# A change to a kernel

A Trainium2 kernel in raw Bass. Each change is traced through the code before it is run; then its result is given, and at the end why.

## The inputs

The reference program's inputs, by name, type and shape:

~~~text
L0_attn_x: float32 [2, 1024, 256]
L0_attn_slope_rate: float32 [16, 1, 1]
L0_attn_W_qkvu: float32 [1024, 256]
L0_attn_W_out: float32 [256, 256]
L0_ffn_wg: float32 [8, 256]
L0_ffn_sh_gate: float32 [512, 256]
L0_ffn_sh_up: float32 [512, 256]
L0_ffn_sh_down: float32 [256, 512]
L0_ffn_ex_gate: float32 [8, 512, 256]
L0_ffn_ex_up: float32 [8, 512, 256]
L0_ffn_ex_down: float32 [8, 256, 512]
L0_c: float32 [2, 256]
L0_wmod: float32 [256, 1536]
~~~

## The kernel

This version passes the check below. Parts that the changes do not touch are left out, as marked.

~~~python
import numpy as np
from contextlib import ExitStack
import concourse.bass as bass
from concourse import mybir
P = 128
B, S, D = 2, 1024, 256
KD = D // P
NH, DH = 16, 16
HP = P // DH
NT = B * S // P
NC = S // P
NE, FF, NSH = 8, 512, 8
KF = FF // P
TOP = 2
PIECE = KD * FF
NPIECE = 3
SLOT = 2 * NPIECE * PIECE
SHARED_AT = NE * SLOT + 4 * NH * P
NG = TOP * NT + NE - 1
ROW = 2 * D
LN_EPS, RMS_EPS = 1e-5, 1e-6
GT = 4
NA = 9
NF = NT + NG
N_IT = NT + 5
GN = GT * P
NV = 2 * (D + DH)
HALF = 2 * (3 * KD * GN) + 2 * GT * NV
RING = (5, 4, 7, 6)
COPIES = NH + 7
PASSES = ((0, 0), (0, 1), (1, 0))
def build(nc, t):
    f32, bf16, i32, u32 = mybir.dt.float32, mybir.dt.bfloat16, mybir.dt.int32, mybir.dt.uint32
    ALU, ACT, AX = mybir.AluOpType, mybir.ActivationFunctionType, mybir.AxisListType
    ctx = ExitStack()
    with ctx:
        def sb(name, shape, dt=f32):
            return ctx.enter_context(nc.sbuf_tensor(name, shape, dt))
        def sem(name):
            return ctx.enter_context(nc.semaphore(name))
        wx = sb("wx", [P, SHARED_AT + SLOT], bf16)
        att = wx[:, 0:SHARED_AT].bitcast(f32)
        at = [0]
        def in_att(n):
            at[0] += n
            return att[:, at[0] - n:at[0]]
        q_hl, k_hl, ufeat, vz = [], [], [], []
        for _ in range(2):
            for hl in (q_hl, k_hl):
                hl.append(in_att(2 * KD * GN).bitcast(bf16).rearrange("p (i a k n) -> p i a k n", i=2, a=2, k=KD))
            ufeat.append(in_att(2 * KD * GN).rearrange("p (i k n) -> p i k n", i=2, k=KD))
            vz.append(in_att(2 * GT * NV).rearrange("p (t n) -> p t n", t=2 * GT))
        assert at[0] == 2 * HALF
        shared_pool = in_att(NT * D)
        h_hl = shared_pool.bitcast(bf16).rearrange("p (i a k n) -> p i a k n", i=4, a=2, k=KD)
        weighted = [shared_pool[:, i * NH * P:(i + 1) * NH * P] for i in range(2)]
        decay = in_att(NH * P).rearrange("p (s n) -> p s n", s=NH)
        masked_state = in_att(4 * D).rearrange("p (b x k n) -> p b x k n", b=B, x=2, k=KD)
        state = in_att(2 * D).rearrange("p (b k n) -> p b k n", b=B, k=KD)
        wqkvu = ufeat[1].rearrange("p i k n -> p (i k n)").rearrange("p (k n) -> p k n", k=KD)
        xres = sb("xres", [P, NT, D])
        h2s = sb("h2s", [P, NT, ROW], bf16)
        w_parts = sb("w_hl", [P, KD * 4 * D])
        w_hl = w_parts[:].bitcast(bf16).rearrange("p (a k n) -> p a k n", a=2, k=KD)
        woutg = sb("woutg", [P, B, KD, D])
        kept = sb("kept", [P, KEPT])
        kept_at = dict(zip(KEPT_PARTS, np.cumsum([0, *KEPT_PARTS.values()]).tolist()))
        def keep(name):
            return kept[:, kept_at[name]:kept_at[name] + KEPT_PARTS[name]]
        ident, ones, rev, parcol, iota, tile_at, eidx, eslot = (keep(n) for n in ("ident", "ones", "rev", "parcol", "iota", "tile_at", "eidx", "eslot"))
        dest_parts = keep("dest_parts").rearrange("p (a m) -> p a m", a=2)
        headm = keep("headm").rearrange("p (k n) -> p k n", k=KD)
        wg = keep("wg").rearrange("p (k n) -> p k n", k=KD)
        identb = sb("identb", [P, P], bf16)
        cT = sb("cT", [P, KD, B])
        cs = sb("cs", [P, KD, B])
        modc = sb("modc", [P, 2, KD, B])
        modr = sb("modr", [P, B, 4, D])
        dq = sb("dq", [P, KD, P])
        dk = sb("dk", [P, NH, DH])
        st1 = sb("st1", [P, NT, 6])
        mv1 = sb("mv1", [P, NT, 2])
        rs1 = sb("rs1", [P, 3, NT])
        st2 = sb("st2", [P, 2, 6])
        mv2 = sb("mv2", [P, 2, 2])
        rs2 = sb("rs2", [P, 2, 6])
        logit = sb("logit", [P, NT, NE])
        early_rows = h2s[:].rearrange("p t d -> p (t d)").bitcast(f32)
        wmod = early_rows[:, 0:KD * 6 * D].rearrange("p (k n) -> p k n", k=KD)
        wout = early_rows[:, KD * 6 * D:KD * 7 * D].rearrange("p (k n) -> p k n", k=KD)
        epst = sb("epst", [P, 2])
        silu_back = sb("silu_back", [P, 1])
        tmp = sb("tmp", [P, 11 * 2 * D + D + 4])
        used = [0]
        def carve(n, dt=f32):
            words = n if dt == f32 else n // 2
            used[0] += words
            return tmp[:, used[0] - words:used[0]] if dt == f32 else tmp[:, used[0] - words:used[0]].bitcast(dt)
        def two_t():
            return carve(2 * D).rearrange("p (a k n) -> p a k n", a=2, k=KD)
        xn = tmp[:, 0:2 * GT * D].rearrange("p (a n) -> p a n", a=2 * GT)
        whole = tmp[:, 2564:2564 + 4 * GN].rearrange("p (j n) -> p j n", j=4)
        carve(2 * D + 4)
        qz = carve(4 * D * 2, bf16).rearrange("p (x a k r n) -> p x a k r n", x=2, a=2, k=KD, r=2)
        qdec = two_t()
        kdec = carve(2 * D).rearrange("p (a n) -> p a n", a=2)
        assert used[0] == 2564
        sq, yfeat = two_t(), two_t()
        xn2 = carve(2 * D).rearrange("p (a n) -> p a n", a=2)
        h2 = carve(2 * D).rearrange("p (a n) -> p a n", a=2)
        h2T = two_t()
        lag = carve(P)
        tabs = carve(P + 3 + NH + KD)
        minus, minus_left = tabs[:, 0:P + 1], tabs[:, P + 1:P + 2]
        slr, slc, slots_slope = (tabs[:, P + 2:P + 2 + NH], tabs[:, P + 2 + NH:P + 2 + NH + KD],
                                 tabs[0:NH, P + 2 + NH + KD:P + 3 + NH + KD])
        decay_row = state[0:NH, 0].rearrange("p k n -> p (k n)")[:, 0:2 * P - 1]
        idle_operand = state[:, 1].rearrange("p k n -> p (k n)").bitcast(bf16)
        at_rows = [slice(32 * a, 32 * a + B) for a in range(2)]
        modrow = masked_state.rearrange("p b x k n -> p (b x k n)")[:, 0:2 * D].rearrange("p (c n) -> p c n", c=2)
        sgn, mag = masked_state.rearrange("p b x k n -> p (b x k n)")[:, 2 * D:4 * D].rearrange("p (c n) -> p c n", c=2)[:, 0], state[:, 0].rearrange("p k n -> p (k n)")
        def at_tmp(word, n, dt=f32):
            return tmp[:, word:word + n] if dt == f32 else tmp[:, word:word + n].bitcast(dt)
        xT = [at_tmp(i * D, D, bf16) for i in range(2)]
        sg = [at_tmp(516, FF), at_tmp(1540, FF)]
        hf = [at_tmp(1028, FF), at_tmp(5128, FF)]
        hs = [at_tmp(2052, FF, bf16), at_tmp(2564, FF, bf16)]
        xg = [at_tmp(3076 + i * (D + TOP), D + TOP, u32) for i in range(2)]
        yb = [at_tmp(3592 + i * D, D) for i in range(2)]
        hsT = [at_tmp(4104 + i * FF, FF, bf16) for i in range(2)]
        mark_low = [woutg[:].rearrange("p b k n -> p (b k n)").bitcast(bf16).rearrange("p (n m) -> p n m", n=NT),
                    w_parts[:, 0:NT * P // 2].bitcast(bf16).rearrange("p (n m) -> p n m", n=NT)]
        mark_tile = at_tmp(3076, TOP * NT * NG // 2, bf16).rearrange("p (m j) -> p m j", j=NG)
        marked = at_tmp(3076 + TOP * NT * NG // 2, TOP * NT * NG, bf16).rearrange("p (m a j) -> p m a j", a=2, j=NG)
        gates = [woutg[:].rearrange("p b k n -> p (b k n)")[:, i * D:(i + 1) * D] for i in range(2)]
        summed_in = att[:, 0:NT * D].rearrange("p (t n) -> p t n", t=NT)
        shared_out = h2s[:].rearrange("p t d -> p (t d)").bitcast(f32).rearrange("p (t d) -> p t d", t=NT)
        def home(x, q):
            at_ = x * SLOT + 2 * q * PIECE
            return wx[:, at_:at_ + 2 * PIECE].bitcast(f32)
        early_stage = att[:, 0:NPIECE * PIECE]
        rt = w_parts[:]
        rused = [0]
        def route(n, dt=f32):
            rused[0] += n
            a = rt[:, rused[0] - n:rused[0]]
            return a if dt == f32 else a.bitcast(dt)
        def route3(dt=f32):
            return route(NT * NE, dt).rearrange("p (t e) -> p t e", t=NT)
        eq, pick, rest, pos = (route3() for _ in range(4))
        m12 = route(TOP * NT * NE).rearrange("p (c t e) -> p c t e", c=TOP, t=NT)
        sel = route(TOP * NT * NE).rearrange("p (c t e) -> p c t e", c=TOP, t=NT)
        mx, f1, mx2, f2, behind, e2, den = (route(NT) for _ in range(7))
        w12 = route(TOP * NT).rearrange("p (t a) -> p t a", a=TOP)
        w1 = route(NT)
        picked = route(NT * NE // 2).bitcast(bf16)
        slots = route(TOP * NT)
        slots_i, place, first = (route(TOP * NT, i32) for _ in range(3))
        dest, empty, low_part, batch, other = (route(NG) for _ in range(5))
        late_i = route(NG, i32)
        of_slots = dk[:].rearrange("p h d -> p (h d)")
        second, slot_w = of_slots[:, 0:NG], of_slots[:, NG:2 * NG]
        place_i, none_i, dst_i = (of_slots[:, i * NG:(i + 1) * NG].bitcast(u32) for i in range(2, 5))
        tiles, tiles_end, base = (route(NE) for _ in range(3))
        left, whole_tiles = (route(NE, i32) for _ in range(2))
        gej = at_tmp(5640, NG * NE // 2, bf16)[0:1].rearrange("p (j e) -> p j e", j=NG)
        by_rank = at_tmp(4948, NG * NE // 2, bf16)[0:1].rearrange("p (j e) -> p j e", j=NG)
        spare = at_tmp(5640 + NG * NE // 2, NG)
        slot_f, need_f = route(NG), route(NG)
        need_of = route(NG, i32)[0:1]
        key, rank = route(NE), route(NE)
        ahead, turn_of = (route(NE * NE).rearrange("p (a b) -> p a b", a=NE) for _ in range(2))
        tiles_ahead = rest.rearrange("p t e -> p (t e)")[:, 0:NE * NE].rearrange("p (a b) -> p a b", a=NE)
        order_f = route(NE + 1)
        assert rused[0] <= KD * 4 * D
        order = sb("order", [1, NE + 1], i32)
        slot_of = sb("slot_of", [1, NG], i32)
        src_i = sb("src_i", [P, NG], u32)
        ustrict = sb("ustrict", [P, P], bf16)
        onesb = sb("onesb", [P, P], bf16)
        ps = ctx.enter_context(nc.psum_tensor("ps", [P, 8, 512], f32))
        def half(bank, at, n=P):
            return ps[:, bank, at:at + n]
        names = ("decay_tables_loaded lag_loaded ident_loaded u_weights_loaded decay_zeros decay_row_made decay_stored decay_loaded "
                 "idle_zeroed c_exp c_one c_inverse qkvu_loaded wout_loaded c_loaded tables_loaded wmod_cols_loaded wmod_rows_loaded "
                 "values_zeroed late_values_zeroed first_whole first_u_taken tables_made c_silu eps_set decays_made key_decay_made "
                 "woutg_made mod_cols mod_products mod_rows_taken mod_rows_stored mod_rows mod_sign mod_size mod_small "
                 "ln1_stats ln1_moments ln1_root ln1_inverse ln1_shift ln1_rows ln1_turned inputs_high part_low "
                 "projected u_taken v_taken qk_whole qk_high qkvu_high qkvu_low "
                 "q_masked q_summed q_decayed k_turned k_decayed scores weighted values_added "
                 "kv_product state_made state_masked state_decayed squares y_gated "
                 "out_product rms_root rms_inverse x1_made ln2_stats ln2_moments ln2_root ln2_inverse "
                 "ln2_shift ln2_rows h2_scaled h2_made h2_high h2_low h2_turned h2_taken logit_product "
                 "logits_taken counts_loaded expert_high expert_low "
                 "shared_loaded shared_high shared_low routing routing_exp ranks rows_found "
                 "low_marked tile_marked marks_weighted rows_turned rows_taken shared_rows_taken gate_product "
                 "up_product gate_silu inner_made inner_high inner_low inner_turned inner_taken "
                 "weight_made down_product shared_taken result_made gate_weighted gate_scaled x1_stored weights_stored rows_added "
                 "base_weighted last_weighted summed out_stored").split()
        s = {n: sem("s_" + n) for n in names}
        s_xg = [sem(f"s_xg{i}") for i in range(2)]
        s_x = [sem(f"s_xin{g}") for g in range(NT // GT)]
        s_rows = [sem(f"s_rows{i}") for i in range(NT // 4)]
        s_sum = [sem(f"s_sum{i}") for i in range(6)]
        s_ld = [sem(f"s_ld{q}") for q in range(NPIECE)]
        TURN_BANKS = ((0, 1), (2, 3))
        KT_BANK, OUT_BANK, O_BANK, H_BANK = 5, 4, 6, 7
        ROW_BANK, GATE_BANKS, UP_BANKS, DOWN_BANKS, FREE_BANK = 0, (1, 3), (2, 5), (6, 4), 7
        block = ctx.enter_context(nc.Block())
        def wait(eng, name, value):
            if not isinstance(value, int) or value > 0:
                eng.wait_ge(s[name] if isinstance(name, str) else name, value)
        def token_group(i):
            return i // B + NT // GT // B * (i % B)
        def tile_of(n):
            c, b = n // B, n % B
            return c + NC * b, b, B * (c // GT) + b, c % GT
        def group_start(n):
            return (n // B) % GT == 0
        WHOLE = {}
        for kind, i in (("h", 0), ("h", 1), ("qk", 0), ("h", 2), ("qk", 1), ("h", 3), ("qk", 2), ("qk", 3)):
            for j in range(KD if kind == "h" else 2 * KD):
                WHOLE[kind, i, j] = len(WHOLE)
        def low_of(kind, i, j):
            return WHOLE[kind, i, j] + 1
        def zeros_beside(x, par):
            at_ = (DH, D)[par]
            return vz[x][:, :, at_:at_ + D].rearrange("p t (g z) -> p t g z", z=2 * DH)[:, :, :, 0:DH]
        def mine(n, last=NT):
            return 0 <= n < last
        NSTATE = NT - B
        def attention_over(e):
            e.wait_ge(s["logits_taken"], NT)
            e.wait_ge(s["h2_low"], NT)
            e.wait_ge(s["h2_high"], NT)
            e.wait_ge(s["h2_turned"], NT)
            e.wait_ge(s["x1_made"], NT)
        def routed(f):
            return NA <= f < NA + NG
        def shared_of(f):
            return f if f < NA else f - NG
        def is_tile(f):
            return 0 <= f < NF
        def inner_free(e, f):
            if routed(f - 2):
                wait(e, "inner_turned", f - 2 - NA + 1)
            else:
                wait(e, "down_product", f - 1)
        def down_free(e, f):
            if routed(f - 2):
                wait(e, "result_made", f - 1 - NA)
            elif f - 2 < NA:
                wait(e, "shared_taken", f - 1)
            else:
                wait(e, "last_weighted", shared_of(f - 2) + 1 - NA)
        def weights(part, low):
            return low * NPIECE * PIECE + part * PIECE
        PIECES_AT = {5: ((0, 0),), 6: ((0, 1), (0, 2))}
        PIECES_AT.update({NA - 1 + 4 * (x - 1) + q: ((x, q),) for x in range(1, NE) for q in range(NPIECE)})
        ROUTING_AT = {4: 19, 5: 7, 6: 2, 7: 14, 8: 4}
        RANK_AT, MARK_AT, FIND_AT, EXP_AT = 4, 5, 7, 5
        RT_PICKED, RT_BEHIND, RT_PLACED, RT_ORDER, RT_WEIGHTS, RT_SLOTS, RT_FLAGS = 12, 13, 24, 31, 36, 49, 52
        SUMS_AT = {NF - 2: ((12, 13), (5, 6), (13, 14)), NF - 1: ((0, 4), (6, 7)), NF: ((8, 12), (4, 5), (14, 15)),
                   NF + 1: ((7, 8),), NF + 2: ((15, 16),)}
        SUM_ORDER = [part for f in SUMS_AT for part in SUMS_AT[f]]
        SUM_LOADS = ((12, 14), (4, 6), (0, 4), (6, 8), (8, 12), (14, 16))
        def taken(e, f):
            if routed(f):
                wait(e, "rows_taken", f - NA + 1)
            elif f >= 0:
                wait(e, "shared_rows_taken", shared_of(f) + 1)
        @block.sync
        def _(e):
            xin = t["x"].rearrange("(t p) d -> p t d", p=P)
            def load_x(i):
                g = token_group(i)
                e.dma_start(xres[:, GT * g:GT * (g + 1), :], xin[:, GT * g:GT * (g + 1), :]).then_inc(s_x[i], 16)
            load_x(0)
            e.dma_start(wmod[:, :, 0:2 * D], t["wmod"][:, :, 0:2 * D]).then_inc(s["wmod_cols_loaded"], 16)
            e.dma_start(ident, t["kept"][:, 0:P]).then_inc(s["ident_loaded"], 16)
            e.dma_start(wqkvu[:, :, 3 * D:4 * D], t["wqkvu"][:, :, 3 * D:4 * D]).then_inc(s["u_weights_loaded"], 16)
            load_x(1)
            e.dma_start(wqkvu[:, :, 0:3 * D], t["wqkvu"][:, :, 0:3 * D]).then_inc(s["qkvu_loaded"], 16)
            load_x(2)
            load_x(3)
            e.dma_start(kept[:, P:KEPT], t["kept"][:, P:KEPT]).then_inc(s["tables_loaded"], 16)
            e.dma_start(lag, t["lag"]).then_inc(s["lag_loaded"], 16)
            e.dma_start(spare, t["spare"]).then_inc(s["counts_loaded"], 16)
            e.dma_start(wmod[:, :, 2 * D:6 * D], t["wmod"][:, :, 2 * D:6 * D]).then_inc(s["wmod_rows_loaded"], 16)
            e.dma_start(wout, t["wout"]).then_inc(s["wout_loaded"], 16)
            e.wait_ge(s["decay_zeros"], 1)
            e.wait_ge(s["decay_row_made"], 1)
            e.dma_start(t["decay_rows"].rearrange("c h m -> h c m")[:, :, 0:2 * P - 1],
                        decay_row.unsqueeze(1).to_broadcast([NH, COPIES, 2 * P - 1])).then_inc(s["decay_stored"], 16)
            e.wait_ge(s["decay_stored"], 16)
            pitch = NH * 2 * P
            for a in range(NH):
                e.dma_start(decay[8 * a:8 * a + 8], bass.AP(t["decay_rows"].tensor, P - 1 + a * (pitch - 8),
                                                            [[pitch - 1, 8], [2 * P, NH], [1, P]])).then_inc(s["decay_loaded"], 16)
            e.wait_ge(s["mod_small"], 4)
            for a in range(2):
                e.dma_start(t["mod"][:, 2 * a * D:2 * (a + 1) * D], modrow[at_rows[a]].rearrange("p c n -> p (c n)")).then_inc(s["mod_rows_stored"], 16)
            e.wait_ge(s["mod_rows_stored"], 32)
            e.dma_start(modr[:].rearrange("p b j n -> p b (j n)"),
                        t["mod"].unsqueeze(0).to_broadcast([P, B, 4 * D])).then_inc(s["mod_rows"], 16)
            first = NT // 2
            e.wait_ge(s["k_turned"], first)
            e.wait_ge(s["kv_product"], first)
            e.wait_ge(s["q_masked"], B * first)
            e.wait_ge(s["q_summed"], first - B)
            e.wait_ge(s["scores"], first)
            e.wait_ge(s["values_added"], first)
            e.wait_ge(s["y_gated"], first)
            for q in range(NPIECE):
                e.dma_start(early_stage[:, q * PIECE:(q + 1) * PIECE], t["wexp"][NSH, :, q, :]).then_inc(s["shared_loaded"], 16)
            def load_expert(n, x):
                for q in range(NPIECE):
                    wait(e, s_ld[q], 16 * n)
                    e.dma_start(home(x, q), t["wexp"][x, :, q, :]).then_inc(s_ld[q], 16)
            load_expert(0, 1)
            load_expert(1, 2)
            def store_x1(first, last):
                e.wait_ge(s["x1_made"], last)
                for b in range(B):
                    tiles_ = slice(first // B + NC * b, last // B + NC * b)
                    e.dma_start(t["sums"][0:B * S, :].rearrange("(t p) d -> p t d", p=P)[:, tiles_, :], xres[:, tiles_, :]).then_inc(s["x1_stored"], 16)
            store_x1(0, 8)
            e.dma_start(t["sums"][B * S:B * S + P, :], xres[:, 0, :]).then_inc(s["x1_stored"], 16)
            store_x1(8, 12)
            e.wait_ge(s["kv_product"], NSTATE)
            e.wait_ge(s["state_made"], NSTATE)
            e.wait_ge(s["state_masked"], NSTATE)
            e.wait_ge(s["q_summed"], NT - B)
            e.wait_ge(s["y_gated"], NT)
            e.wait_ge(s["values_added"], NT)
            e.wait_ge(s["scores"], NT)
            for x in range(3, NE):
                load_expert(x - 1, x)
            e.wait_ge(s["shared_low"], NPIECE)
            load_expert(NE - 1, 0)
            store_x1(12, NT)
            e.wait_ge(s["routing"], RT_WEIGHTS)
            e.dma_start(t["h2rows"][:, D:].rearrange("(t p) d -> p t d", p=P), w12.bitcast(u32)).then_inc(s["weights_stored"], 16)
            e.wait_ge(s["rows_added"], 16 * NG)
            e.wait_ge(s["down_product"], NA + NG)
            rows_of = t["sums"][0:B * S, :].rearrange("(t p) d -> p t d", p=P)
            out_of = t["out"].rearrange("(t p) d -> p t d", p=P)
            for i, (first, last) in enumerate(SUM_LOADS):
                e.dma_start(summed_in[:, first:last], rows_of[:, first:last, :]).then_inc(s_sum[i], 16)
            for i, (first, last) in enumerate(SUM_ORDER):
                e.wait_ge(s["summed"], i + 1)
                e.dma_start(out_of[:, first:last, :], summed_in[:, first:last]).then_inc(s["out_stored"], 16)
            e.wait_ge(s["out_stored"], 16 * len(SUM_ORDER))
        @block.gpsimd
        def _(e):
            for par in range(2):
                e.memset(zeros_beside(0, par), 0.0).then_inc(s["values_zeroed"], 1)
            e.wait_ge(s["mod_rows"], 16)
            e.wait_ge(s["wout_loaded"], 16)
            e.wait_ge(s["scores"], 2)
            for b in range(B):
                e.tensor_tensor(woutg[:, b], wout, modr[:, b, 0:1, :].to_broadcast([P, KD, D]), ALU.mult).then_inc(s["woutg_made"], 1)
            def step_attention(n):
                h, w = n - 4, n - 1
                if mine(h):
                    p, b = h % 2, h % B
                    wait(e, "ln2_rows", h + 1)
                    e.tensor_tensor(xn2[:, p], xn2[:, p], modr[:, b, 2], ALU.mult).then_inc(s["h2_scaled"], 1)
                    wait(e, "h2_scaled", h + 1)
                    wait(e, "h2_turned", h - 1)
                    wait(e, "h2_high", h - 1)
                    e.tensor_tensor(h2[:, p], xn2[:, p], modr[:, b, 1], ALU.add).then_inc(s["h2_made"], 1)
                if mine(w, NSTATE):
                    b, x = w % B, w // B % 2
                    wait(e, "state_made", w + 1)
                    wait(e, "values_added", w - 1)
                    e.tensor_tensor(masked_state[:, b, x], state[:, b], headm, ALU.mult).then_inc(s["state_masked"], 1)
                if mine(n) and n >= B:
                    _, b, i, j = tile_of(n)
                    if group_start(n):
                        wait(e, "part_low", low_of("qk", i, KD - 1))
                    if n == B:
                        e.wait_ge(s["decays_made"], KD)
                    wait(e, "values_added", n - 1)
                    parts = q_hl[i // 2][:, i % 2, :, :, j * P:(j + 1) * P]
                    p = n % 2
                    e.tensor_tensor(qdec[:, p], parts[:, 0], parts[:, 1], ALU.add).then_inc(s["q_summed"], 1)
                    wait(e, "q_summed", n - B + 1)
                    e.tensor_tensor(qdec[:, p], qdec[:, p], dq[:, :, :], ALU.mult).then_inc(s["q_decayed"], 1)
                if mine(h):
                    tile = tile_of(h)[0]
                    wait(e, "h2_high", h + 1)
                    e.tensor_tensor(h2s[:, tile, D:2 * D], h2[:, h % 2], h2s[:, tile, 0:D], ALU.subtract).then_inc(s["h2_low"], 1)
            for n in range(N_IT):
                step_attention(n)
            def gather(j):
                wait(e, "weight_made", j - 1)
                e.indirect_dma_start(xg[(NA + j) % 2], None, t["h2rows"],
                                     bass.IndirectOffsetOnAxis(ap=src_i[:, j:j + 1], axis=0)).then_inc(s_xg[(NA + j) % 2], 16)
            def add_rows(j):
                wait(e, "result_made", j + 1)
                wait(e, "rows_added", 16 * j)
                e.indirect_dma_start(t["sums"], bass.IndirectOffsetOnAxis(ap=dst_i[:, j:j + 1], axis=0),
                                     yb[(NA + j) % 2], None, compute_op=ALU.add).then_inc(s["rows_added"], 16)
            def base(g):
                tile, b, _, _ = tile_of(g)
                e.wait_ge(s["shared_taken"], g + 1)
                e.tensor_tensor(shared_out[:, tile], shared_out[:, tile], modr[:, b, 3], ALU.mult).then_inc(s["base_weighted"], 1)
            e.wait_ge(s["rows_found"], 1)
            for i in range(NT // 4):
                e.wait_ge(s_rows[i], 64)
            e.wait_ge(s["weights_stored"], 16)
            gather(0)
            gather(1)
            for j in range(NG + 4):
                if j + 2 < NG:
                    gather(j + 2)
                if j == 4:
                    e.wait_ge(s["rows_found"], 2)
                    e.wait_ge(s["x1_stored"], 16 * (3 * B + 1))
                if 0 <= j - 4:
                    add_rows(j - 4)
                if 0 <= j - 6 < NA:
                    base(j - 6)
        @block.scalar
        def _(e):
            e.dma_start(cT[:], t["cT"]).then_inc(s["c_loaded"], 16)
            e.dma_start(tabs, t["decay_tables"]).then_inc(s["decay_tables_loaded"], 16)
            e.wait_ge(s["c_loaded"], 16)
            e.activation(cs[:], cT[:], ACT.Exp, scale=-1.0).then_inc(s["c_exp"], 1)
            e.wait_ge(s["decay_tables_loaded"], 16)
            e.activation(decay_row[:, P - 1:2 * P - 1], minus[0:NH, 0:P], ACT.Exp, scale=slots_slope).then_inc(s["decay_row_made"], 1)
            for k in range(KD):
                e.activation(dq[:, k, :], minus[:, 1:P + 1], ACT.Exp, scale=slc[:, k:k + 1]).then_inc(s["decays_made"], 1)
            e.activation(dk[:, :, :], slr.unsqueeze(2).to_broadcast([P, NH, DH]), ACT.Exp, scale=minus_left).then_inc(s["key_decay_made"], 1)
            e.wait_ge(s["eps_set"], 2)
            def ln1_root(groups):
                for i in groups:
                    wait(e, "ln1_moments", GT * (i + 1))
                    e.activation(rs1[:, 0, GT * i:GT * (i + 1)], mv1[:, GT * i:GT * (i + 1), 1], ACT.Sqrt, bias=epst[:, 0:1]).then_inc(s["ln1_root"], 1)
            def weights_high(c):
                part = slice((3, 2, 0, 1)[c] * D, (3, 2, 0, 1)[c] * D + D)
                e.wait_ge(s["qkvu_loaded" if c else "u_weights_loaded"], 16)
                e.activation(w_hl[:, 0, :, part], wqkvu[:, :, part], ACT.Copy).then_inc(s["qkvu_high"], 1)
            def fill_whole(kind, i, j, src, func, **scaled):
                at_ = WHOLE[kind, i, j]
                wait(e, "part_low", at_ - 3)
                return e.activation(whole[:, at_ % 4], src, func, **scaled)
            def inputs(i):
                b = i % B
                e.wait_ge(s["ln1_turned"], GT * (i + 1))
                e.wait_ge(s["mod_cols"], 1)
                for k in range(KD):
                    src = ps[:, TURN_BANKS[i % 2][k], :]
                    scaled = dict(scale=modc[:, 1, k, b:b + 1], bias=modc[:, 0, k, b:b + 1])
                    fill_whole("h", i, k, src, ACT.Identity, **scaled).then_inc(s["inputs_high"], 1)
                    e.activation(h_hl[:, i, 0, k, :], src, ACT.Identity, **scaled).then_inc(s["inputs_high"], 1)
            def first_inputs():
                e.wait_ge(s["ln1_turned"], GT)
                e.wait_ge(s["mod_cols"], 1)
                for k in range(KD):
                    wait(e, "first_whole", k)
                    e.activation(h_hl[:, 0, 0, k, :], ps[:, TURN_BANKS[0][k], :], ACT.Identity, scale=modc[:, 1, k, 0:1],
                                 bias=modc[:, 0, k, 0:1]).then_inc(s["inputs_high"], 2)
            def take_first_u():
                for x in range(KD):
                    e.wait_ge(s["projected"], x + 1)
                    e.activation(ufeat[0][:, 0, x, :], ps[:, RING[x], :], ACT.Copy).then_inc(s["first_u_taken"], 1)
            def take_values(i):
                e.wait_ge(s[("values_zeroed", "late_values_zeroed")[i // 2]], 2)
                for x in range(2):
                    e.wait_ge(s["projected"], 8 * i + 2 + x + 1)
                    for y in range(2):
                        plain = vz[i // 2][:, GT * (i % 2) + 2 * x + y].rearrange("p (r z) -> p r z", r=2)[:, :, 0:D].rearrange(
                            "p r (g z) -> p g r z", g=8)[:, :, :, 0:DH]
                        e.activation(plain, half(RING[(8 * i + 2 + x) % 4], y * D, D).rearrange("p (g r z) -> p g r z", g=8, r=2),
                                     ACT.Copy).then_inc(s["v_taken"], 1)
            def queries_keys(i):
                for j in range(2 * KD):
                    e.wait_ge(s["projected"], 8 * i + 4 + j + 1)
                    src = ps[:, RING[(8 * i + 4 + j) % 4], :]
                    fill_whole("qk", i, j, src, ACT.Silu).then_inc(s["qk_whole"], 1)
                    dst = (q_hl, k_hl)[j // KD][i // 2][:, i % 2, 0, j % KD, :]
                    e.activation(dst, src, ACT.Silu).then_inc(s["qk_high"], 1)
            def mask_queries(n):
                _, b, i, j = tile_of(n)
                if group_start(n):
                    wait(e, "qk_high", 2 * KD * i + KD)
                    wait(e, "part_low", low_of("qk", i, KD - 1))
                if n == 0:
                    e.wait_ge(s["ln1_turned"], NT)
                wait(e, "scores", n - 1)
                for r in range(2):
                    e.activation(qz[:, n % 2, :, :, r, :], q_hl[i // 2][:, i % 2, :, :, j * P:(j + 1) * P], ACT.Copy,
                                 scale=parcol[:, r:r + 1]).then_inc(s["q_masked"], 1)
            def step_attention(n):
# ... lines 497 to 532 left out
                if n in (9, 10, 11):
                    q = n - 9
                    at_ = SHARED_AT + weights(q, 0)
                    e.wait_ge(s["shared_loaded"], 16 * NPIECE)
                    e.activation(wx[:, at_:at_ + PIECE], early_stage[:, q * PIECE:(q + 1) * PIECE], ACT.Copy).then_inc(s["shared_high"], 1)
                if mine(l):
# ... lines 539 to 543 left out
            def split_high(x, q):
                if q == 0:
                    if x == 0:
                        e.wait_ge(s["routing"], RT_ORDER)
                    loaded_at[x] = e.value_load(order[0:1, x + 1:x + 2], min_val=0, max_val=(NE - 1) * SLOT)
                wait(e, "expert_low", NPIECE * x)
                e.wait_ge(s_ld[q], 16 * NE)
                to = loaded_at[x - 1] if x else NE * SLOT
                e.activation(wx[:, bass.ds(to + weights(q, 0), PIECE)] if x else wx[:, to + weights(q, 0):to + weights(q, 0) + PIECE],
                             wx[:, bass.ds(loaded_at[x] + 2 * q * PIECE, 2 * PIECE)].bitcast(f32), ACT.Copy).then_inc(s["expert_high"], 1)
            def mark_places():
                e.wait_ge(s["tile_marked"], 1)
                e.activation(marked[:, :, 1], mark_tile, ACT.Copy, scale=dest_parts[:, 1, 0:1]).then_inc(s["marks_weighted"], 1)
            def take_rows(f):
                if is_tile(f) and not routed(f):
                    wait(e, "rows_turned", f + 1)
                    wait(e, "up_product", f - 1)
                    e.activation(xT[f % 2], half(ROW_BANK, 0, D).bitcast(bf16), ACT.Copy).then_inc(s["shared_rows_taken"], 1)
            def take_shared(f):
                if 0 <= f < NA:
                    wait(e, "down_product", f + 1)
                    e.wait_ge(s_rows[f // 4], 64)
                    e.activation(shared_out[:, tile_of(f)[0]], half(DOWN_BANKS[f % 2], 0, D), ACT.Copy).then_inc(s["shared_taken"], 1)
            def take_inner(f):
                if is_tile(f) and routed(f):
                    wait(e, "inner_turned", f - NA + 1)
                    wait(e, "down_product", f - 1)
                    e.activation(hsT[f % 2], ps[:, FREE_BANK, :].bitcast(bf16), ACT.Copy).then_inc(s["inner_taken"], 1)
            def middle(f):
                if is_tile(f):
# ... lines 574 to 577 left out
                    if f == EXP_AT:
                        softmax()
                    for piece in PIECES_AT.get(f, ()):
                        split_high(*piece)
                    wait(e, "inner_made", f + 1)
# ... lines 583 to 586 left out
            def weigh_gate(f):
                if is_tile(f) and routed(f):
                    j = f - NA
                    wait(e, "result_made", j - 1)
                    if j == 0:
                        e.wait_ge(s["ranks"], 2)
                        e.wait_ge(s["routing"], RT_FLAGS)
                    e.activation(gates[f % 2], modr[:, 0, 3], ACT.Copy, scale=other[:, j:j + 1]).then_inc(s["gate_weighted"], 1)
            def softmax():
                e.wait_ge(s["routing"], RT_BEHIND)
                e.activation(e2, behind, ACT.Exp).then_inc(s["routing_exp"], 1)
                e.activation(silu_back[:], epst[:, 0:1], ACT.Silu)
# ... lines 599 to 628 left out
            middle(f - 1)
            for f in range(f, NF + 3):
                take_inner(f - 2)
                take_rows(f + 1)
# ... lines 633 to 638 left out
        def _(e):
# ... lines 640 to 652 left out
            def tables():
                e.wait_ge(s["ident_loaded"], 16)
                e.wait_ge(s["tables_loaded"], 16)
                e.wait_ge(s["lag_loaded"], 16)
                e.tensor_copy(identb[:], ident[:]).then_inc(s["tables_made"], 1)
                e.tensor_copy(onesb[:], ones[:]).then_inc(s["tables_made"], 1)
                e.tensor_scalar(ustrict[:], lag, 1.0, None, ALU.is_ge).then_inc(s["tables_made"], 1)
            def moments(i):
                g = token_group(i)
                e.wait_ge(s_x[i], 16)
                for j in range(GT):
                    e.bn_stats(st1[:, GT * i + j, :], xres[:, GT * g + j, :]).then_inc(s["ln1_stats"], 1)
                e.wait_ge(s["ln1_stats"], GT * (i + 1))
                for j in range(GT):
                    e.bn_aggr(mv1[:, GT * i + j, :], st1[:, GT * i + j, :]).then_inc(s["ln1_moments"], 1)
# ... lines 668 to 681 left out
            def first_inputs():
                e.wait_ge(s["mod_cols"], 1)
                e.wait_ge(s["ln1_turned"], GT)
                for k in (1, 0):
                    wait(e, "inputs_high", 2 * (1 - k))
                    e.tensor_scalar(whole[:, WHOLE["h", 0, k]], ps[:, TURN_BANKS[0][k], :], modc[:, 1, k, 0:1], modc[:, 0, k, 0:1],
                                    ALU.mult, ALU.add).then_inc(s["first_whole"], 1)
                e.wait_ge(s["first_whole"], KD)
            def inputs_low(i):
                for k in range(KD):
                    e.wait_ge(s["inputs_high"], 2 * (KD * i + k + 1))
                    e.tensor_tensor(h_hl[:, i, 1, k, :], whole[:, WHOLE["h", i, k] % 4], h_hl[:, i, 0, k, :], ALU.subtract).then_inc(s["part_low"], 1)
            def take_u(i, parts=range(KD)):
                for x in parts:
                    e.wait_ge(s["projected"], 8 * i + x + 1)
                    if i == 2:
                        e.wait_ge(s["qkvu_low"], 4)
                    e.tensor_copy(ufeat[i // 2][:, i % 2, x, :], ps[:, RING[(8 * i + x) % 4], :]).then_inc(s["u_taken"], 1)
            def queries_keys_low(i, parts=range(2 * KD)):
                for j in parts:
                    e.wait_ge(s["qk_high"], 2 * KD * i + j + 1)
                    e.wait_ge(s["qk_whole"], 2 * KD * i + j + 1)
                    hl = (q_hl, k_hl)[j // KD][i // 2]
                    e.tensor_tensor(hl[:, i % 2, 1, j % KD, :], whole[:, WHOLE["qk", i, j] % 4],
                                    hl[:, i % 2, 0, j % KD, :], ALU.subtract).then_inc(s["part_low"], 1)
            def weights_low(c):
                part = slice((3, 2, 0, 1)[c] * D, (3, 2, 0, 1)[c] * D + D)
                e.wait_ge(s["qkvu_high"], c + 1)
                e.tensor_tensor(w_hl[:, 1, :, part], wqkvu[:, :, part], w_hl[:, 0, :, part], ALU.subtract).then_inc(s["qkvu_low"], 1)
# ... lines 711 to 733 left out
            def decay_scores(n):
                wait(e, "scores", n + 1)
                wait(e, "values_added", n - 1)
                if n == 0:
                    e.wait_ge(s["decay_loaded"], 16 * NH)
                e.tensor_tensor(weighted[n % 2], ps[:, 0:4, :].rearrange("p j n -> p (j n)"),
                                decay.rearrange("p s n -> p (s n)"), ALU.mult).then_inc(s["weighted"], 1)
            loaded_at = {}
            def split_low(x, q):
                if q == 0:
                    e.wait_ge(s["routing"], RT_ORDER)
                    loaded_at[x] = e.value_load(order[0:1, x + 1:x + 2], min_val=0, max_val=(NE - 1) * SLOT)
                e.wait_ge(s["expert_high"], NPIECE * x + q + 1)
                to = loaded_at[x - 1] if x else NE * SLOT
                part = [wx[:, bass.ds(to + weights(q, a), PIECE)] if x else wx[:, to + weights(q, a):to + weights(q, a) + PIECE] for a in range(2)]
                e.tensor_tensor(part[1], wx[:, bass.ds(loaded_at[x] + 2 * q * PIECE, 2 * PIECE)].bitcast(f32), part[0],
                                ALU.subtract).then_inc(s["expert_low"], 1)
# ... lines 751 to 837 left out
            def link(ins):
                ins.then_inc(s["routing"], 1)
                count[0] += 1
                e.wait_ge(s["routing"], count[0])
            def over(a):
                return a.unsqueeze(2).to_broadcast([P, NT, NE])
            def routing():
                revb = rev[:, :].unsqueeze(1).to_broadcast([P, NT, NE])
                m1, m2 = m12[:, 0], m12[:, 1]
                def first_largest(logits, largest, mark, onehot):
                    yield link(e.tensor_reduce(largest, logits, AX.X, ALU.max))
                    yield link(e.tensor_tensor(eq, logits, over(largest), ALU.is_equal))
                    yield link(e.tensor_tensor(pick, eq, revb, ALU.mult))
                    yield link(e.tensor_reduce(mark, pick, AX.X, ALU.max))
                    yield link(e.tensor_tensor(onehot, revb, over(mark), ALU.is_equal))
# ... lines 853 to 913 left out
                yield link(e.tensor_scalar(need_f[0:1], slot_f[0:1], float(NE - 1), None, ALU.min))
                yield link(e.tensor_scalar(need_of[:], need_f[0:1], float(NPIECE), float(NPIECE), ALU.mult, ALU.add))
                yield link(e.tensor_tensor(gej, need_f[0:1].unsqueeze(2).to_broadcast([1, NG, NE]),
                                           eidx[0:1].unsqueeze(1).to_broadcast([1, NG, NE]), ALU.is_equal))
# ... lines 918 to 927 left out
            def take_rows(f):
                if is_tile(f) and routed(f):
                    wait(e, "rows_turned", f + 1)
                    wait(e, "up_product", f - 1)
                    e.tensor_copy(xT[f % 2].bitcast(u32), half(ROW_BANK, 0, D).bitcast(u32)).then_inc(s["rows_taken"], 1)
                    j = f - NA
                    w = xg[f % 2][:, D:].bitcast(f32)
                    e.scalar_tensor_tensor(out=slot_w[:, j:j + 1], in0=w[:, 1:2], scalar=second[:, j:j + 1], in1=w[:, 0:1],
                                           op0=ALU.mult, op1=ALU.add).then_inc(s["weight_made"], 1)
            def make_inner(f):
                if is_tile(f):
                    p = f % 2
                    wait(e, "up_product", f + 1)
                    wait(e, "gate_silu", f + 1)
                    if routed(f):
                        j = f - NA
                        wait(e, "weight_made", j + 1)
                        e.scalar_tensor_tensor(out=hf[p], in0=ps[:, UP_BANKS[p], :], scalar=slot_w[:, j:j + 1], in1=sg[p],
                                               op0=ALU.mult, op1=ALU.mult).then_inc(s["inner_made"], 1)
                    else:
                        e.tensor_tensor(hf[p], ps[:, UP_BANKS[p], :], sg[p], ALU.mult).then_inc(s["inner_made"], 1)
            def inner_low(f):
                if is_tile(f):
                    q = f % 2
                    wait(e, "inner_high", f + 1)
                    e.tensor_tensor(hs[q][:, FF:2 * FF], hf[q], hs[q][:, 0:FF], ALU.subtract).then_inc(s["inner_low"], 1)
            def scale_gate(f):
                if is_tile(f) and routed(f):
                    j = f - NA
                    wait(e, "gate_weighted", j + 1)
                    e.scalar_tensor_tensor(out=gates[f % 2], in0=modr[:, 1, 3], scalar=batch[:, j:j + 1], in1=gates[f % 2],
                                           op0=ALU.mult, op1=ALU.add).then_inc(s["gate_scaled"], 1)
            def take_result(f):
                if is_tile(f) and routed(f):
                    j = f - NA
                    wait(e, "down_product", f + 1)
                    wait(e, "rows_added", 16 * (j - 1))
                    wait(e, "gate_scaled", j + 1)
                    e.tensor_tensor(yb[f % 2], half(DOWN_BANKS[f % 2], 0, D), gates[f % 2], ALU.mult).then_inc(s["result_made"], 1)
                elif is_tile(f) and f >= NA:
                    tile, b, _, _ = tile_of(shared_of(f))
                    wait(e, "down_product", f + 1)
                    e.tensor_tensor(shared_out[:, tile], half(DOWN_BANKS[f % 2], 0, D), modr[:, b, 3], ALU.mult).then_inc(s["last_weighted"], 1)
            def add_up(first, last):
                e.wait_ge(s_sum[[a <= first < b for a, b in SUM_LOADS].index(True)], 16)
                for tile in range(first, last):
                    g = B * (tile % NC) + tile // NC
                    if g < NA:
                        wait(e, "base_weighted", g + 1)
                    else:
                        wait(e, "last_weighted", g - NA + 1)
                e.tensor_tensor(summed_in[:, first:last], shared_out[:, first:last], summed_in[:, first:last], ALU.add).then_inc(s["summed"], 1)
            todo = routing()
# ... lines 981 to 990 left out
            make_inner(f - 1)
            for f in range(f, NF + 3):
                take_rows(f + 1)
                inner_low(f - 1)
# ... lines 995 to 997 left out
                for _ in range(ROUTING_AT.get(f, 0)):
                    next(todo)
                for piece in PIECES_AT.get(f - 1, ()):
                    split_low(*piece)
                for part in SUMS_AT.get(f, ()):
                    add_up(*part)
            assert not list(todo)
        @block.tensor
        def _(e):
            def keep_busy(times):
                for _ in range(times):
                    e.matmul(ps[:, 3, :], idle_operand[:, 0:P], idle_operand, start=True, stop=True)
# ... lines 1010 to 1019 left out
            def turn(i):
                for j in range(GT):
                    n = GT * i + j
                    e.wait_ge(s["ln1_rows"], n + 1)
                    wait(e, "inputs_high", 2 * KD * (i - 1))
                    for k in range(KD):
                        ins = e.transpose(half(TURN_BANKS[i % 2][k], j * P), xn[:, n % (2 * GT), k * P:(k + 1) * P], ident[:])
                    ins.then_inc(s["ln1_turned"], 1)
# ... lines 1028 to 1030 left out
            def mod_rows():
                e.wait_ge(s["wmod_rows_loaded"], 16)
                e.wait_ge(s["inputs_high"], 2 * KD * NT // GT)
                for kk in range(KD):
                    for a in range(2):
                        ins = e.matmul(ps[at_rows[a], 2 + a, :], cs[:, kk, :], wmod[:, kk, 2 * D + 512 * a:2 * D + 512 * (a + 1)],
                                       start=kk == 0, stop=kk == KD - 1)
                ins.then_inc(s["mod_products"], 1)
            def bank_free(i, x):
                if x < 4:
                    wait(e, "qk_high", 2 * KD * (i - 1) + x + 1)
                elif x < 6:
                    wait(e, "u_taken" if i else "first_u_taken", KD * max(i - 1, 0) + x - 3)
                else:
                    wait(e, "v_taken", GT * i + 2 * (x - 5))
                if i == 0 and x == 1:
                    e.wait_ge(s["mod_cols"], 1)
# ... lines 1048 to 1107 left out
            TURN_BEHIND = {(0, 3): 1, (1, 1): 2, (1, 5): 3}
# ... lines 1109 to 1142 left out
            def turn_h2(h):
                wait(e, "h2_made", h + 1)
                wait(e, "logits_taken", h)
                for k in range(KD):
                    ins = e.transpose(half(H_BANK, k * P), h2[:, h % 2, k * P:(k + 1) * P], ident[:])
                ins.then_inc(s["h2_turned"], 1)
# ... lines 1149 to 1161 left out
            def logits(h):
                wait(e, "h2_taken", h + 1)
                for k in range(KD):
                    ins = e.matmul(half(H_BANK, D), h2T[:, h % 2, k, :], wg[:, k, :], start=k == 0, stop=k == KD - 1)
                ins.then_inc(s["logit_product"], 1)
# ... lines 1167 to 1191 left out
            def turn_rows(f):
                if routed(f):
                    j = f - NA
                    e.wait_ge(s_xg[f % 2], 16 * (j // 2 + 1))
                    rows = xg[f % 2][:, 0:D].bitcast(bf16)
# ... lines 1197 to 1206 left out
            def load_place(f):
                j = f - NA
                slots_at[f] = e.value_load(slot_of[0:1, j:j + 1], min_val=0, max_val=NE * SLOT)
                needs_at[f] = e.value_load(need_of[0:1, j:j + 1], min_val=NPIECE, max_val=NPIECE * NE)
            def gate_or_up(f, part):
                p = f % 2
# ... lines 1213 to 1234 left out
            def turn_inner(f):
                wait(e, "inner_low", f + 1)
                wait(e, "inner_taken", f - NA)
                for m in range(2 * KF):
                    ins = e.transpose(ps[:, FREE_BANK, :].bitcast(bf16)[:, m * P:(m + 1) * P], hs[f % 2][:, m * P:(m + 1) * P], identb[:])
                ins.then_inc(s["inner_turned"], 1)
            def down(f):
# ... lines 1242 to 1244 left out
                if routed(f):
                    wait(e, "inner_taken", f - NA + 1)
                else:
                    wait(e, "inner_low", f + 1)
# ... lines 1249 to 1256 left out
            def step(f):
# ... lines 1258 to 1268 left out
                if is_tile(f - 2):
                    down(f - 2)
                if f == NA - 1:
                    e.wait_ge(s["routing"], RT_SLOTS)
                    load_place(NA)
                if is_tile(f - 1) and routed(f - 1):
                    turn_inner(f - 1)
            def rank():
                e.wait_ge(s["routing"], RT_PICKED)
                e.matmul(half(FREE_BANK, 0, NT * NE), ustrict[:], picked, start=True, stop=False, skip_group_check=True)
                for k in range(1, NT):
                    e.matmul(half(FREE_BANK, k * NE, (NT - k) * NE), onesb[:], picked[:, 0:(NT - k) * NE],
                             start=False, stop=False, skip_group_check=True)
                for k in range(NT):
                    ins = e.matmul(half(FREE_BANK, NT * NE, NE), onesb[:], picked[:, k * NE:(k + 1) * NE],
                                   start=False, stop=k == NT - 1, skip_group_check=True)
                ins.then_inc(s["ranks"], 1)
            def find_rows():
                e.wait_ge(s["marks_weighted"], 2)
                for m in range(TOP * NT):
                    c, n = m // NT, m % NT
                    if n == 0:
                        e.wait_ge(s["low_marked"], c + 1)
                        e.wait_ge(s["routing"], RT_PLACED)
                    ins = e.matmul(half(FREE_BANK, 0, 2 * NG), mark_low[c][:, n], marked[:, m].rearrange("p a j -> p (a j)"),
                                   start=m == 0, stop=m == TOP * NT - 1)
                ins.then_inc(s["ranks"], 1)
            for n in range(NT):
                step_attention(n)
            for n in range(NT, N_IT):
                f = n - NT - 1
                if n == NT:
                    values(n - 1)
                    e.wait_ge(s["weighted"], NT)
                    e.wait_ge(s["shared_low"], NPIECE)
                    e.wait_ge(s["state_made"], NSTATE)
                    turn_rows(0)
# ... lines 1306 to 1326 left out
            attention_over(e)
            for f in range(N_IT - NT - 1, NF + 3):
                step(f)
KEPT_PARTS = dict(ident=P, ones=P, headm=KD * P, wg=KD * P, rev=NE, parcol=2, iota=P, tile_at=NG, dest_parts=2 * TOP * NT, eidx=NE, eslot=NE)
KEPT = sum(KEPT_PARTS.values())
def constants():
# ... lines 1333 to 1335 left out
    return dict(
        lag=np.maximum(m[None, :] - m[:, None], 0).astype(f),
        minus=np.concatenate([np.tile(-np.arange(P + 1), (P, 1)), (m + 1 - P)[:, None]], 1).astype(f),
# ... lines 1339 to 1341 left out
        rev=np.tile(NE - np.arange(NE), (P, 1)).astype(f),
        parcol=(m[:, None] // DH % 2 == np.arange(2)[None, :]).astype(f),
        spare=np.broadcast_to(TOP * B * S + P + m[:, None], (P, NG)).astype(f),
        iota=np.tile(m, (P, 1)).astype(f),
        eidx=np.tile(np.arange(NE), (P, 1)).astype(f),
        eslot=np.tile(SLOT * np.arange(NE), (P, 1)).astype(f),
        tile_at=np.tile(P * np.arange(NG), (P, 1)).astype(f),
        dest_parts=np.concatenate([np.broadcast_to(np.arange(TOP * NT)[None, :] + 1, (P, TOP * NT)), np.broadcast_to(m[:, None], (P, TOP * NT))], 1).astype(f),
    )
def layout(i):
    def rows(w):
        return np.ascontiguousarray(w.reshape(-1, P, w.shape[-1]).transpose(1, 0, 2))
# ... lines 1354 to 1371 left out
    a["wg"] = a["wg"].reshape(P, KD * P)
    a.update(constants())
    a["kept"] = np.concatenate([a.pop(n) for n in KEPT_PARTS], 1)
    a["decay_tables"] = np.concatenate([a.pop(n) for n in ("minus", "slr", "slc", "slots_slope")], 1)
    return a
def kernel(**inputs):
# ... lines 1378 to 1381 left out
    t = {n: nc.dram_tensor("in_" + n, a.shape, mybir.dt.from_np(a.dtype), kind="ExternalInput").ap()
         for n, a in arrays.items()}
    t["h2rows"] = nc.dram_tensor("h2rows", [B * S, D + TOP], mybir.dt.uint32).ap()
    t["sums"] = nc.dram_tensor("sums", [B * S + P, D], mybir.dt.float32).ap()
    t["decay_rows"] = nc.dram_tensor("decay_rows", [COPIES, NH, 2 * P], mybir.dt.float32).ap()
    t["mod"] = nc.dram_tensor("mod_rows", [B, 4 * D], mybir.dt.float32).ap()
    t["out"] = nc.dram_tensor("out", [B * S, D], mybir.dt.float32, kind="ExternalOutput").ap()
# ... lines 1389 to 1392 left out
~~~

## The check

Each version is built for the chip and then run in the instruction-level simulator with its race detector on. The run must end, and the outputs must be finite and agree with the reference within bounds. A version can fail by a data race, a semaphore race, a deadlock, NaN or inf, wrong values, a read of memory that it has not written, or a refusal by the build. The simulator fills memory that was never written with NaN and refuses most reads of bytes that still belong to an earlier tile.

## Change 1, to the kernel above

~~~diff
--- before.py
+++ after.py
@@ -20,7 +20,7 @@
 ROW = 2 * D
 LN_EPS, RMS_EPS = 1e-5, 1e-6
 GT = 4
-NA = 9
+NA = 11
 NF = NT + NG
 N_IT = NT + 5
 GN = GT * P
@@ -255,15 +255,14 @@
                 wait(e, "last_weighted", shared_of(f - 2) + 1 - NA)
         def weights(part, low):
             return low * NPIECE * PIECE + part * PIECE
-        PIECES_AT = {5: ((0, 0),), 6: ((0, 1), (0, 2))}
-        PIECES_AT.update({NA - 1 + 4 * (x - 1) + q: ((x, q),) for x in range(1, NE) for q in range(NPIECE)})
+        PIECES_AT = {NA - 3 + q: ((0, q),) for q in range(NPIECE)}
+        PIECES_AT.update({NA + 4 * (x - 1) + q: ((x, q),) for x in range(1, NE) for q in range(NPIECE)})
         ROUTING_AT = {4: 19, 5: 7, 6: 2, 7: 14, 8: 4}
         RANK_AT, MARK_AT, FIND_AT, EXP_AT = 4, 5, 7, 5
         RT_PICKED, RT_BEHIND, RT_PLACED, RT_ORDER, RT_WEIGHTS, RT_SLOTS, RT_FLAGS = 12, 13, 24, 31, 36, 49, 52
-        SUMS_AT = {NF - 2: ((12, 13), (5, 6), (13, 14)), NF - 1: ((0, 4), (6, 7)), NF: ((8, 12), (4, 5), (14, 15)),
-                   NF + 1: ((7, 8),), NF + 2: ((15, 16),)}
+        SUMS_AT = {NF - 1: ((0, 3), (13, 14), (6, 7)), NF: ((3, 6), (8, 10), (14, 15)), NF + 1: ((10, 13), (7, 8)), NF + 2: ((15, 16),)}
         SUM_ORDER = [part for f in SUMS_AT for part in SUMS_AT[f]]
-        SUM_LOADS = ((12, 14), (4, 6), (0, 4), (6, 8), (8, 12), (14, 16))
+        SUM_LOADS = ((0, 3), (13, 15), (3, 6), (6, 8), (8, 13), (15, 16))
         def taken(e, f):
             if routed(f):
                 wait(e, "rows_taken", f - NA + 1)
~~~

### Trace

1. Diff, in order. `NA` goes from 9 to 11. This moves the first routed tile and the trailing shared tiles, `shared_of`, `taken`, `down_free`, `base`, `take_shared`, the `xg`/`yb` parity and the final wait `NA + NG`. `PIECES_AT` re-times the expert splits, touching `expert_high`, `expert_low` and `wx`. `SUMS_AT` and `SUM_LOADS` regroup the final sums, touching `s_sum`, `summed`, `summed_in` and `shared_out`.

2. Sizes: `NG = 2*16+7 = 39` and `NF = 55`, both unchanged. Shared tiles are f = 0..10 and 50..54 (`shared_of` 11..15); routed tiles are f = 11..49.

3. Does parity break? The gather writes `xg[(NA + j) % 2]` and increments the same-indexed semaphore; `turn_rows` waits `s_xg[f % 2]` for `16 * (j // 2 + 1)`. With f = 11 + j, j = 0 gives buffer 1 and 16, j = 2 gives buffer 1 and 32, j = 38 gives buffer 1 and 320. Both sides index by the parity of `NA + j`, so the buffers agree.

4. Do the bases keep up? `if 0 <= j - 6 < NA` calls `base(0)`..`base(10)` at j = 6..16, inside `range(NG + 4)`. `take_shared` raises `shared_taken` to 11, waiting on `s_rows[f // 4]`, at most index 2. `base(10)` needs 11, which is reached.

5. Do the sums cover everything? With `g = B * (tile % NC) + tile // NC`, tiles 13, 6, 14, 7, 15 have g = 11, 12, 13, 14, 15, made at f = 50..54; the other tiles have g ≤ 10 and wait on `base_weighted`. At 54 the parts need at most g = 12 (f = 51); at 55, g = 13; at 56, g = 14; at 57, g = 15. The old table had the same three-step distance at its tightest. The parts cover 0..15 once.

6. Load grouping: (0,3)→0, (13,14) and (14,15)→1, (3,6)→2, (6,7) and (7,8)→3, (8,10) and (10,13)→4, (15,16)→5. Each part lies in one load, and six semaphores exist. The loads wait for `down_product` 50, past the last routed tile, f = 49.

7. Does the rank-0 split overwrite the shared weights, still used at f = 8..10? Its target starts at `NE * SLOT` = 49152 and ends at 55296; `SHARED_AT` is 57344. The ranges are disjoint.

8. Splits by hand. Scalar `middle(f)`: (0,0) at 8, (0,1) at 9, (0,2) at 10, then (1,0) at 11. Vector runs `split_low` for `PIECES_AT.get(f - 1)`, so the low halves fall in iterations 9, 10 and 11. `expert_low` reaches 3 only near the end of vector iteration 11. Previously it reached 3 in iteration 7, two steps before the first routed tile.

9. What precedes that `split_low` in iteration 11? The prologue has `make_inner(f - 1)`; the loop prints `take_rows(f + 1)`, `inner_low(f - 1)`, three omitted lines, then routing, splits and sums. The loop's `make_inner` can only be among the omitted lines, and following the prologue its argument is f. So `make_inner(11)` precedes `split_low(0, 2)` and waits for `up_product` 12.

10. Who raises `up_product` to 12? `gate_or_up(11, ...)` on the tensor queue, which reads rank 0's weights. `load_place` gives its requirement: `need_of` is `need_f * NPIECE + NPIECE`, with `min_val=NPIECE`, so at least 3, all pieces of rank 0. The wait itself is among the left-out lines. If it uses the loaded value as it stands, tensor waits for `expert_low` 3, vector waits for `up_product` 12, and vector's third low half stands behind that wait. That is a cycle on every schedule. The Trainium skill's PSUM page says the VectorE queue is strict FIFO, so `split_low` cannot overtake.

11. Could a per-piece wait break the cycle? Gate and up need only pieces 0 and 1, whose low halves come in iterations 9 and 10. That would need the threshold lowered before use; the printed multiplier and offset describe a whole expert.

12. Later ranks: x = 1 finishes low in iteration 14, x = 2 in 18. If rank 0 fills at least four tiles, rank 1 starts at f ≥ 15, and its split finishes one iteration earlier. Rank 0 follows a schedule one step later than this pattern.

13. Weighing: sums, parity and memory placement hold. The decisive place is `NA - 3 + q`, putting rank 0's last piece in the vector iteration of the first tile that needs it, behind `make_inner`. The forecast is a hang at f = 11, with the unseen form of the tensor wait as the remaining doubt.

Verdict before the run: it deadlocks (chance of passing: 32 in 100).

### Result

The version deadlocked.

~~~text
DeadlockException: Deadlock detected!
simulate(): machine quiescent with 5 timeline(s) still parked — deadlock:
  Core 0: DVE waits for PE, PE waits for DVE.
  Core 0: DVE is stuck at I-3254 (EventSemaphore, just before kernel.py:944): s_up_product (Sem201) is 11 and must be >= 12. PE I-6906 (Matmult, kernel.py:1222) would add 1, but comes 26 instructions after I-13492, where PE is stuck; 43 more instructions would add to it.
  Core 0: PE is stuck at I-13492 (FusedRegOps, just before kernel.py:1222): s_expert_low (Sem186) is 2 and must be >= 3. DVE I-3257 (TensorTensor, kernel.py:748) would add 1, but comes 3 instructions after I-3254, where DVE is stuck; 21 more instructions would add to it.
  Core 0: SP is stuck at I-166 (EventSemaphore, just before kernel.py:348): s_rows_added (Sem216) is 0 and must be >= 624. PL I-461 (DMACopy, kernel.py:402) would add 16, but comes 8 instructions after I-446, where PL is stuck; 38 more instructions would add to it.
  Core 0: ACT is stuck at I-1532 (EventSemaphore, just before kernel.py:576): s_gate_product (Sem200) is 11 and must be >= 12. PE I-6856 (Matmult, kernel.py:1222) would add 1, but comes 9 instructions after I-13492, where PE is stuck; 43 more instructions would add to it.
  Core 0: PL is stuck at I-446 (RegisterMove, just before kernel.py:397): s_weight_made (Sem208) is 2 and must be >= 3. DVE I-3269 (TensorScalarPtr, kernel.py:934) would add 1, but comes 6 instructions after I-3254, where DVE is stuck; 36 more instructions would add to it.
~~~

## Trying a fix

Steps 8 to 10 found this. DVE stands at s_up_product 11 of 12, three instructions before the third low half; PE's s_expert_low is 2 of 3. The base `NA - 3` must be one lower, so that piece (0, 2) precedes the wait for tile 11.

~~~diff
--- before.py
+++ after.py
@@ -256,5 +256,5 @@
         def weights(part, low):
             return low * NPIECE * PIECE + part * PIECE
-        PIECES_AT = {NA - 3 + q: ((0, q),) for q in range(NPIECE)}
+        PIECES_AT = {NA - 4 + q: ((0, q),) for q in range(NPIECE)}
         PIECES_AT.update({NA + 4 * (x - 1) + q: ((x, q),) for x in range(1, NE) for q in range(NPIECE)})
         ROUTING_AT = {4: 19, 5: 7, 6: 2, 7: 14, 8: 4}
~~~

High halves of rank 0 move to 7, 8 and 9, low halves to vector iterations 8, 9 and 10. `expert_low` reaches 3 with only `up_product` 11 required before it. `RT_ORDER` was already met for a split at 5. Keys stay distinct, since rank 1 starts at 11. The remaining risk is that later ranks finish only one iteration before their earliest tile, as rank 0 now does, and that the regrouped sums have not run yet. Chance of passing: 87 in 100.

The patched version passed the check.

The run confirms that one step earlier for rank 0 is enough, and that the later ranks and regrouped sums pass on this input; the patched version was not run on a chip. The patch cures the fault. It gives up one step of the change's delay for rank 0 and keeps one piece per step. The forecast's `up_product` 11 rests on a loop call of `make_inner` that is not printed.

## Why change 1 failed

An engine's wait cannot be met by an increment that its own stream issues later, or by one that depends on such an increment. This follows from in-order issue on each engine and from the waits in the code. Before the change `PIECES_AT` ended rank 0 at 6 with `NA = 9`, so its last low half came in iteration 7, two before the first routed tile. A chip would hang too: the semaphore waits are in the program.

The trace in hindsight. The forecast of a hang at f = 11 was right. Steps 8 to 10 decided it, and they hold.

Steps 9 and 10 rested on left-out lines: the loop's `make_inner` and the tensor wait. The message settles both: DVE waits for `up_product` 12 three instructions before its third low half, and PE waits for `expert_low` 3. The second also settles step 11's doubt about a per-piece threshold.

Steps 5 and 6 on the sums and step 12 on the later ranks could not be tested by a run that stopped at f = 11. The patched version leaves those lines of the change as they were and passes. That bears them out for the checked input; how many tiles each rank fills depends on the routing.

To carry over. When a change delays a producer in a software-pipelined schedule, place its last increment in its engine's issue order and check that it comes before any wait on that engine which depends on the consumer of that increment.
